# A change to a kernel

A Trainium2 kernel in Tile for eight cores. Each change is traced through the code before it is run; then its result is given, and at the end why.

## The inputs

From the reference program:

~~~python
kernel_name = 'mk_flamingo_gated_d1_seqx_r8_c86733'
~~~

The reference program's inputs, by name, type and shape, before any split over the cores:

~~~text
x: bfloat16 [32, 56, 128]
ctx_768: bfloat16 [32, 1500, 96]
g_xattn: bfloat16 [1]
g_ffn: bfloat16 [1]
L0_xattn_Wq: bfloat16 [128, 128]
L0_xattn_bq: bfloat16 [128]
L0_xattn_Wk: bfloat16 [96, 128]
L0_xattn_bk: bfloat16 [128]
L0_xattn_Wv: bfloat16 [96, 128]
L0_xattn_bv: bfloat16 [128]
L0_xattn_Wo: bfloat16 [128, 128]
L0_xattn_bo: bfloat16 [128]
L0_ffn_Wg: bfloat16 [128, 8]
L0_ffn_bg: bfloat16 [8]
L0_ffn_W1: bfloat16 [8, 128, 512]
L0_ffn_b1: bfloat16 [8, 512]
L0_ffn_W2: bfloat16 [8, 512, 128]
L0_ffn_b2: bfloat16 [8, 128]
~~~

## The kernel

This version passes the check below.

~~~python
import contextlib
import numpy as np
import concourse.bass as bass
import concourse.tile as tile
from concourse import mybir
BF = mybir.dt.bfloat16
F32 = mybir.dt.float32
I32 = mybir.dt.int32
ALU = mybir.AluOpType
ACT = mybir.ActivationFunctionType
AX = mybir.AxisListType
NB, NQ, KC, NCH, D, CD, E, HID = 4, 56, 125, 12, 128, 96, 8, 512
NG, N = 2, 112
EPS_LN = 1e-5
EPS_G = 1e-12
SAFE = 80.0
def input_shard_spec():
    return {
        "x": (("core_a", "core_b", "hbm"), None, None),
        "ctx_768": (("core_a", "core_b", "hbm"), None, None),
    }
def kernel(tc, ins, outs):
    nc = tc.nc
    with contextlib.ExitStack() as st:
        _body(tc, nc, ins, outs[0], st)
def _body(tc, nc, ins, out, st):
    x, ctx = ins["x"], ins["ctx_768"]
    const = st.enter_context(tc.sbuf_pool(name="const", bufs=1))
    work = st.enter_context(tc.sbuf_pool(name="work", bufs=2))
    ppool = st.enter_context(tc.sbuf_pool(name="ppool", bufs=5))
    ps_s = st.enter_context(tc.psum_pool(name="ps_s", bufs=2))
    ps_a = st.enter_context(tc.psum_pool(name="ps_a", bufs=1))
    ps_m = st.enter_context(tc.psum_pool(name="ps_m", bufs=1))
    def s_tile():
        return ps_s.tile([128, 3, 512], F32, name="sps")
    def m_tile(dt=F32):
        return ps_m.tile([128, 512 if dt == F32 else 1024], dt, name="mps")
    def ld(name, shape, src, eng, dt=BF, slow=False):
        t = const.tile(shape, dt, name=name)
        eng.dma_start(out=t[:], in_=src, allow_slow_non_contiguous=slow)
        return t
    def row(v):
        return v.rearrange("(o p) -> o p", o=1)
    def col(v):
        return v.rearrange("(p o) -> p o", o=1)
    sp, aq = nc.sync, nc.scalar
    hp = np.arange(128) // 8
    m4 = (hp[:, None] % 4 == np.arange(4)[None]).astype(np.float32)
    m16 = (hp[:, None] == np.arange(16)[None]).astype(np.float32)
    s12 = np.zeros((128, 2), np.float32)
    s12[1:, 0] = 1.0
    s12[0, 1] = 1.0
    cst = nc.inline_tensor(np.concatenate([m4, s12, m16], 1))
    def ctxsrc(b):
        return ctx[b].rearrange("(p c) d -> p c d", c=NCH)
    xs = [const.tile([N, D], BF, name=f"x{g}") for g in range(NG)]
    ctxs = [const.tile([KC, NCH, CD], BF, name=f"ctx{b}") for b in range(NB)]
    def ldx(g):
        sp.dma_start(out=xs[g][:], in_=x[2 * g:2 * g + 2, :, :].rearrange("b q d -> (b q) d"))
    ldx(0)
    sp.dma_start(out=ctxs[0][:, 0:6, :], in_=ctxsrc(0)[:, 0:6, :])
    wk = ld("wk", [CD, D], ins["L0_xattn_Wk"][:, :], aq)
    wq = ld("wq", [D, D], ins["L0_xattn_Wq"][:, :], aq)
    nc.scalar.preload_act_table(ACT.Exp)
    cf = ld("cf", [128, 22], cst[:], aq, dt=F32)
    bq = ld("bq", [D, 1], col(ins["L0_xattn_bq"]), aq, slow=True)
    wv = ld("wv", [CD, D], ins["L0_xattn_Wv"][:, :], aq)
    sp.dma_start(out=ctxs[0][:, 6:12, :], in_=ctxsrc(0)[:, 6:12, :])
    sp.dma_start(out=ctxs[1][:], in_=ctxsrc(1))
    ldx(1)
    gxf = const.tile([128, 2], BF, name="gxf")
    sp.dma_start(out=gxf[:, 0:1], in_=row(ins["g_xattn"]).to_broadcast([128, 1]), allow_slow_non_contiguous=True)
    sp.dma_start(out=gxf[:, 1:2], in_=row(ins["g_ffn"]).to_broadcast([128, 1]), allow_slow_non_contiguous=True)
    for b in (2, 3):
        sp.dma_start(out=ctxs[b][:], in_=ctxsrc(b))
    wo = ld("wo", [D, D], ins["L0_xattn_Wo"][:, :], sp)
    bv = ld("bv", [D, 1], col(ins["L0_xattn_bv"]), sp, slow=True)
    bo = ld("bo", [1, D], row(ins["L0_xattn_bo"]), sp)
    w1 = ld("w1", [D, E, HID], ins["L0_ffn_W1"].rearrange("e d h -> d e h"), sp)
    w1b = ld("w1b", [D, E, HID], ins["L0_ffn_W1"][:, 0, :].unsqueeze(0).to_broadcast([D, E, HID]), sp)
    w2 = ld("w2", [128, E, 4, D], ins["L0_ffn_W2"].rearrange("e (p j) d -> p e j d", j=4), sp)
    wg = ld("wg", [D, E], ins["L0_ffn_Wg"][:, :], sp)
    bg = ld("bg", [1, E], row(ins["L0_ffn_bg"]), sp)
    b2 = ld("b2", [1, E, D], ins["L0_ffn_b2"][:, :].unsqueeze(0), sp)
    mask4, mask16 = cf[:, 0:4], cf[:, 6:22]
    wz = const.tile([128, 512], BF, name="wz")
    nc.vector.memset(wz[:], 0.0)
    ident = const.tile([128, 128], BF, name="ident")
    nc.gpsimd.memset(ident[:], 1.0)
    nc.gpsimd.affine_select(out=ident[:], in_=ident[:], compare_op=ALU.is_equal, fill=0.0, base=0,
                            pattern=[[-1, 128]], channel_multiplier=1)
    nhalf = const.tile([128, 1], F32, name="nhalf")
    nc.gpsimd.memset(nhalf[:], -0.5)
    ones = const.tile([128, 128], BF, name="ones")
    nc.gpsimd.memset(ones[:], 1.0)
    ee = const.tile([128, 8], F32, name="ee")
    nc.gpsimd.memset(ee[:], float(np.e))
    kT = [const.tile([128, NCH, KC], BF, name=f"kT{b}") for b in range(NB)]
    vv = [const.tile([KC, NCH, D], BF, name=f"v{b}") for b in range(NB)]
    wp = m_tile()
    for _ in range(6):
        nc.tensor.matmul(wp[:], lhsT=wz[:, 0:128], rhs=wz[:], start=True, stop=True)
    def layernorm(src, tag):
        stt = work.tile([N, 6], F32, name=f"bst{tag}")
        mv = work.tile([N, 2], F32, name=f"mv{tag}")
        rs = work.tile([N, 1], F32, name=f"rs{tag}")
        xn = work.tile([N, D], BF, name=f"xn{tag}")
        nc.vector.bn_stats(stt[:], src[:])
        nc.vector.bn_aggr(mv[:], stt[:])
        nc.vector.tensor_scalar(rs[:], mv[:, 1:2], EPS_LN, None, op0=ALU.add)
        nc.gpsimd.tensor_tensor(rs[:], rs[:], nhalf[:N, :], op=ALU.pow)
        nc.vector.tensor_scalar(xn[:], src[:], mv[:, 0:1], rs[:], op0=ALU.subtract, op1=ALU.mult)
        return xn
    qs = const.tile([128, NB, NQ], BF, name="qs")
    OT = [const.tile([128, N], BF, name=f"OT{g}") for g in range(NG)]
    OTs = const.tile([128, NQ], BF, name="OTs")
    nc.gpsimd.memset(OTs[:], 0.0)
    qbd = {}
    qx = {}
    def queries_a(g):
        xn = layernorm(xs[g], f"a{g}")
        tp = m_tile(BF)
        nc.tensor.transpose(tp[:, 0:N], xn[:], ident[:N, :N])
        xnT = work.tile([128, N], BF, name=f"xnTa{g}")
        nc.vector.tensor_copy(xnT[:], tp[:, 0:N])
        qx[g] = xnT
    def queries_b(g):
        xnT = qx[g]
        qp = m_tile()
        nc.tensor.matmul(qp[:, 0:N], lhsT=wq[:], rhs=xnT[:], start=True, stop=True)
        nc.vector.tensor_scalar(qs[:, 2 * g:2 * g + 2, :].rearrange("p b q -> p (b q)"), qp[:, 0:N], bq[:],
                                float(8 ** -0.5), op0=ALU.add, op1=ALU.mult)
    def blockdiag(b):
        qb = const.tile([128, 4, NQ], BF, name=f"qbd{b}")
        nc.vector.tensor_tensor(qb[:], qs[:, b, :].unsqueeze(1).to_broadcast([128, 4, NQ]),
                                mask4.unsqueeze(2).to_broadcast([128, 4, NQ]), op=ALU.mult)
        qbd[b] = qb[:].rearrange("p h n -> p (h n)")
    cTs = {}
    def kv_piece(b, kind, h, early=False):
        if b not in cTs:
            cTs[b] = work.tile([CD, NCH, KC], BF, name="cT")
        cT = cTs[b]
        copy = nc.scalar.copy if early else nc.vector.tensor_copy
        if kind == "T":
            tp = s_tile()[:].rearrange("p a b -> p (a b)").bitcast(BF) if early else m_tile(BF)
            tpv = tp[:, 0:768].rearrange("p (c k) -> p c k", c=6)
            for c in range(6):
                nc.tensor.transpose(tpv[:CD, c, 0:KC], ctxs[b][:, 6 * h + c, :], ident[:KC, :KC])
            copy(cT[:, 6 * h:6 * h + 6, :], tpv[:CD, :, 0:KC])
            return
        c0 = 4 * h
        if kind == "K":
            kp = s_tile()[:, 0, :] if early else m_tile()
            nc.tensor.matmul(kp[:, 0:500], lhsT=wk[:], rhs=cT[:, c0:c0 + 4, :].rearrange("p c k -> p (c k)"),
                             start=True, stop=True)
            copy(kT[b][:, c0:c0 + 4, :].rearrange("p c k -> p (c k)"), kp[:, 0:500])
        else:
            vp = m_tile()
            for c in range(4):
                nc.tensor.matmul(vp[:KC, c * D:(c + 1) * D], lhsT=cT[:, c0 + c, :], rhs=wv[:], start=True, stop=True)
            nc.vector.tensor_copy(vv[b][:, c0:c0 + 4, :].rearrange("p c d -> p (c d)"), vp[:KC, :])
    banks = [(pr, r) for pr in range(6) for r in range(4)]
    sq, pq = {}, {}
    accs = {}
    def QK(U):
        b, u = divmod(U, 8)
        t = s_tile()
        for cc in range(2):
            for i, (pr, r) in enumerate(banks[3 * u:3 * u + 3]):
                nc.tensor.matmul(t[:KC, i, 224 * cc:224 * cc + 224], lhsT=kT[b][32 * r:32 * r + 32, 2 * pr + cc, :],
                                 rhs=qbd[b][32 * r:32 * r + 32, :], start=(cc == 0), stop=(cc == 1),
                                 skip_group_check=True, tile_position=(32 * r, 0))
        sq[U] = t
    def EXP(U):
        p = ppool.tile([KC, 3, 448], BF, name="p")
        nc.scalar.activation(p[:], sq.pop(U)[:KC, :, 0:448], ACT.Exp)
        pq[U] = p
    def AV(b, pr):
        if pr == 0:
            accs[b] = ps_a.tile([128, 512], F32, name="acc")
        acc = accs[b]
        for part in range(2):
            for cc in range(2):
                c = 2 * pr + cc
                for r in range(4):
                    u, i = divmod(4 * pr + r, 3)
                    lhsT = vv[b][:, c, 32 * r:32 * r + 32] if part == 0 else ones[:KC, 0:32]
                    nc.tensor.matmul(acc[32 * r:32 * r + 32, 224 * part:224 * part + 224], lhsT=lhsT,
                                     rhs=pq[8 * b + u][:, i, 224 * cc:224 * cc + 224], start=(c == 0 and part == 0),
                                     stop=(c == NCH - 1), skip_group_check=True, tile_position=(0, 32 * r))
    flag = const.tile([128, 1], I32, name="flag")
    def post(b):
        acc = accs[b]
        o = OT[b // 2][:, NQ * (b % 2):NQ * (b % 2) + NQ]
        tm = work.tile([128, 2, 4, NQ], F32, name="tm")
        nc.vector.tensor_tensor(tm[:], acc[:, 0:448].rearrange("p (s h q) -> p s h q", s=2, h=4),
                                mask4.unsqueeze(1).unsqueeze(3).to_broadcast([128, 2, 4, NQ]), op=ALU.mult)
        rd = work.tile([128, 2, NQ], F32, name="rd")
        nc.vector.tensor_reduce(rd[:], tm[:].rearrange("p s h q -> p s q h"), axis=AX.X, op=ALU.add)
        rc = work.tile([128, NQ], F32, name="rc")
        nc.vector.reciprocal(rc[:], rd[:, 1, :])
        nc.vector.tensor_tensor(o, rd[:, 0, :], rc[:], op=ALU.mult)
    kab = const.tile([128, NB], F32, name="kab")
    def kmax(b):
        nc.vector.tensor_reduce(kab[:, b:b + 1], kT[b][:].rearrange("p c k -> p (c k)"), axis=AX.X, op=ALU.max,
                                apply_absolute_value=True)
    def bound():
        qab = work.tile([128, NB], F32, name="qab")
        nc.vector.tensor_reduce(qab[:], qs[:], axis=AX.X, op=ALU.max, apply_absolute_value=True)
        nc.vector.tensor_tensor(qab[:], qab[:], kab[:], op=ALU.mult)
        bx = work.tile([128, NB, 16], BF, name="bx")
        nc.vector.tensor_tensor(bx[:], qab[:].unsqueeze(2).to_broadcast([128, NB, 16]),
                                mask16.unsqueeze(1).to_broadcast([128, NB, 16]), op=ALU.mult)
        bp = m_tile()
        nc.tensor.matmul(bp[:, 0:64], lhsT=ones[:], rhs=bx[:].rearrange("p b h -> p (b h)"), start=True, stop=True)
        ok = work.tile([128, 64], F32, name="ok")
        nc.vector.tensor_scalar(ok[:], bp[:, 0:64], SAFE, None, op0=ALU.is_le)
        om = work.tile([128, 1], F32, name="om")
        nc.vector.tensor_reduce(om[:], ok[:], axis=AX.X, op=ALU.min)
        nc.vector.tensor_scalar(flag[:], om[:], -1.0, 1.0, op0=ALU.mult, op1=ALU.add)
    def exact_attention():
        for b in range(NB):
            acc = m_tile()
            for r in range(4):
                for hf in range(2):
                    t = s_tile()
                    for i in range(3):
                        nc.tensor.matmul(t[:N, i, 0:500], lhsT=qbd[b][32 * r:32 * r + 32, N * hf:N * hf + N],
                                         rhs=kT[b][32 * r:32 * r + 32, 4 * i:4 * i + 4, :].rearrange("p c k -> p (c k)"),
                                         start=True, stop=True, tile_position=(32 * r, 0))
                    nm = work.tile([N, 1], F32, name="nm")
                    nc.vector.tensor_reduce(nm[:], t[:N, :, 0:500], axis=AX.XY, op=ALU.max, negate=True)
                    p = work.tile([N, 3, 500], BF, name="pe")
                    sm = work.tile([N, 1], F32, name="sme")
                    nc.scalar.activation(p[:], t[:N, :, 0:500], ACT.Exp, bias=nm[:], accum_out=sm[:])
                    nc.vector.reciprocal(sm[:], sm[:])
                    nc.vector.tensor_scalar(p[:], p[:], sm[:], None, op0=ALU.mult)
                    tp = s_tile()[:].rearrange("p a b -> p (a b)").bitcast(BF).rearrange("p (a b) -> p a b", a=3)
                    pf = p[:].rearrange("p a k -> p (a k)")
                    for c in range(NCH):
                        nc.tensor.transpose(tp[:KC, c // 4, N * (c % 4):N * (c % 4) + N], pf[:, KC * c:KC * c + KC],
                                            ident[:N, :N])
                    pT = work.tile([KC, 3, 4 * N], BF, name="pT")
                    nc.vector.tensor_copy(pT[:], tp[:KC, :, 0:4 * N])
                    for c in range(NCH):
                        nc.tensor.matmul(acc[32 * r:32 * r + 32, N * hf:N * hf + N], lhsT=vv[b][:, c, 32 * r:32 * r + 32],
                                         rhs=pT[:, c // 4, N * (c % 4):N * (c % 4) + N], start=(c == 0 and hf == 0),
                                         stop=(c == NCH - 1), skip_group_check=True, tile_position=(0, 32 * r))
            tm = work.tile([128, 4, NQ], F32, name="tme")
            nc.vector.tensor_tensor(tm[:], acc[:, 0:224].rearrange("p (h q) -> p h q", h=4),
                                    mask4.unsqueeze(2).to_broadcast([128, 4, NQ]), op=ALU.mult)
            o = OTs[:] if b == 3 else OT[b // 2][:, NQ * (b % 2):NQ * (b % 2) + NQ]
            with nc.allow_low_precision("one nonzero term per sum"):
                nc.vector.tensor_reduce(o, tm[:].rearrange("p h q -> p q h"), axis=AX.X, op=ALU.add)
    tg = const.tile([128, 2], F32, name="tg")
    tgx, tgf = tg[:, 0:1], tg[:, 1:2]
    xb = {}
    def residual_bias():
        bvb = const.tile([128, 128], BF, name="bvb")
        nc.gpsimd.tensor_copy(bvb[:], bv[:].to_broadcast([128, 128]))
        bps = m_tile()
        nc.tensor.matmul(bps[:, 0:D], lhsT=bvb[:], rhs=wo[:], start=True, stop=False)
        nc.tensor.matmul(bps[:, 0:D], lhsT=ones[0:1, :], rhs=bo[:], start=False, stop=True)
        btg = const.tile([128, D], F32, name="btg")
        nc.vector.tensor_scalar(btg[:], bps[:, 0:D], tgx, None, op0=ALU.mult)
        for g in range(NG):
            xb[g] = const.tile([N, D], F32, name=f"xb{g}")
            nc.gpsimd.tensor_tensor(xb[g][:], xs[g][:], btg[:N, :], op=ALU.add)
    def w1_prep(e0, e1):
        for e in range(e0, e1):
            nc.gpsimd.tensor_tensor(w1[:, e, :], w1[:, e, :], w1b[:, e, :], op=ALU.subtract)
        if e1 == E:
            sp.dma_start(out=w1[0:1, :, :], in_=ins["L0_ffn_b1"][:, :].unsqueeze(0))
    S = [dict() for _ in range(NG)]
    def ffn_norm(g):
        s = S[g]
        ap = m_tile()
        nc.tensor.matmul(ap[:N, 0:D], lhsT=OT[g][:], rhs=wo[:], start=True, stop=True)
        x2 = const.tile([N, D], F32, name=f"x2{g}")
        nc.vector.scalar_tensor_tensor(x2[:], ap[:N, 0:D], tgx[:N, :], xb[g][:], op0=ALU.mult, op1=ALU.add)
        s["xn"], s["y"] = layernorm(x2, f"f{g}"), x2
    def ffn_transpose(g):
        s = S[g]
        xn = s["xn"]
        tp = m_tile(BF)
        nc.tensor.transpose(tp[:, 0:N], xn[:], ident[:N, :N])
        s["xf"] = const.tile([128, N], BF, name=f"xf{g}")
        nc.vector.tensor_scalar(s["xf"][:], tp[:, 0:N], cf[:, 4:5], cf[:, 5:6], op0=ALU.mult, op1=ALU.add)
        s["xg"] = const.tile([128, N], BF, name=f"xg{g}")
        nc.vector.tensor_copy(s["xg"][:], tp[:, 0:N])
    def ffn_gate(g):
        s = S[g]
        gp = m_tile()
        nc.tensor.matmul(gp[:N, 0:8], lhsT=s["xg"][:], rhs=wg[:], start=True, stop=False, skip_group_check=True)
        nc.tensor.matmul(gp[:N, 0:8], lhsT=ones[0:1, 0:N], rhs=bg[:], start=False, stop=True, skip_group_check=True)
        w = lambda nm, k=8: work.tile([N, k], F32, name=f"{nm}{g}")
        L, mx, mk, ex, em, sm, dn = w("L"), w("mx"), w("mk"), w("ex"), w("em"), w("sm", 2), w("dn", 1)
        nc.vector.tensor_copy(L[:], gp[:N, 0:8])
        nc.vector.max(mx[:], L[:])
        nc.vector.tensor_scalar(ex[:], L[:], mx[:, 0:1], None, op0=ALU.subtract)
        nc.gpsimd.tensor_tensor(ex[:], ee[:N, :], ex[:], op=ALU.pow)
        nc.vector.tensor_scalar(mk[:], L[:], mx[:, 1:2], None, op0=ALU.is_ge)
        nc.vector.tensor_tensor(em[:], ex[:], mk[:], op=ALU.mult)
        nc.vector.tensor_reduce(sm[:, 0:1], ex[:], axis=AX.X, op=ALU.add)
        nc.vector.tensor_reduce(sm[:, 1:2], em[:], axis=AX.X, op=ALU.add)
        nc.vector.scalar_tensor_tensor(dn[:], sm[:, 0:1], EPS_G, sm[:, 1:2], op0=ALU.mult, op1=ALU.max)
        nc.vector.reciprocal(dn[:], dn[:])
        gg = const.tile([N, 8], F32, name=f"gg{g}")
        nc.vector.tensor_scalar(gg[:], em[:], dn[:], tgf[:N, :], op0=ALU.mult, op1=ALU.mult)
        s["gg"] = gg
    def ffn_up(g, k):
        s = S[g]
        lo, hi = 12 * k, min(32, 12 * k + 12)
        t = s_tile()
        for i in range(lo, hi):
            e, jj = divmod(i, 4)
            j = i - lo
            nc.tensor.matmul(t[:, j // 4, (j % 4) * N:(j % 4) * N + N], lhsT=w1[:, e, jj:HID:4], rhs=s["xf"][:],
                             start=True, stop=True)
        a = (hi - lo) // 4
        nc.scalar.activation(s["h"][:, lo:hi, :].rearrange("p (a i) n -> p a (i n)", a=a), t[:, 0:a, 0:4 * N], ACT.Gelu)
    def ffn_down(g, e):
        s = S[g]
        ep = m_tile() if e % 2 else ps_a.tile([128, 512], F32, name="acc")
        for jj in range(4):
            nc.tensor.matmul(ep[:N, 0:D], lhsT=s["h"][:, 4 * e + jj, :], rhs=w2[:, e, jj, :], start=(jj == 0), stop=False)
        nc.tensor.matmul(ep[:N, 0:D], lhsT=ones[0:1, 0:N], rhs=b2[:, e, :], start=False, stop=True)
        dst = s["yo"] if e == E - 1 else s["y"]
        nc.vector.scalar_tensor_tensor(dst[:], ep[:N, 0:D], s["gg"][:, e:e + 1], s["y"][:], op0=ALU.mult, op1=ALU.add)
    for g in range(NG):
        S[g]["h"] = const.tile([128, 32, N], BF, name=f"h{g}")
        S[g]["yo"] = const.tile([N, D], BF, name=f"yo{g}")
        S[g]["every"] = const.tile([N, 8, D], BF, name=f"every{g}")
    def gather(g):
        ev = S[g]["every"]
        with tc.collective(replica_groups=[list(range(8))], shared_outs=[ev[:]], sems=1) as cc:
            (recv,) = cc.sems
            inc = cc.remote_dma_broadcast_einops(ev[:], S[g]["yo"][:], remote_sem=recv, repeat="R p f -> S p R f")
            cc.wait_inc(recv, inc, acquire=[ev[:]])
        dst = out.rearrange("(r b) q d -> r b q d", r=8)[:, 2 * g:2 * g + 2, :, :].rearrange("r b q d -> (b q) r d")
        sp.dma_start(out=dst, in_=ev[:])
    def P(b, ks):
        return [lambda k=k: kv_piece(b, k[0], int(k[1])) for k in ks.split()]
    fill = {U: [] for U in range(32)}
    fill[0] += P(0, "K2")
    fill[1] += P(0, "V1") + [lambda: nc.scalar.activation(tg[:], gxf[:], ACT.Tanh), lambda: blockdiag(1)]
    fill[2] += P(0, "V2")
    fill[3] += [lambda: queries_a(1), lambda: kmax(0)]
    for b in range(1, 4):
        for i, ks in enumerate(("T0", "K0", "T1", "K1", "K2 V0", "V1", "", "V2")):
            fill[8 * b - 4 + i] += P(b, ks)
        fill[8 * b + 2] += [lambda b=b: kmax(b)]
    fill[10] += [lambda: queries_b(1)]
    fill[11] += [lambda: blockdiag(2)]
    fill[8] += [lambda: w1_prep(0, 4)]
    fill[12] += [lambda: w1_prep(4, 8)]
    fill[18] += [residual_bias]
    fill[20] += [lambda: blockdiag(3)]
    fill[26] += [bound]
    fill[28] += [lambda: ffn_norm(0)]
    fill[29] += [lambda: ffn_transpose(0)]
    fill[30] += [lambda: ffn_gate(0)]
    IF_AT = 28
    with tc.manual_schedule(engines={mybir.EngineType.PE}):
        queries_a(0)
        kv_piece(0, "T", 0, early=True)
        kv_piece(0, "K", 0, early=True)
        queries_b(0)
        blockdiag(0)
        QK(0)
        QK(1)
        kv_piece(0, "T", 1)
        kv_piece(0, "K", 1)
        kv_piece(0, "V", 0)
        for U in range(32):
            EXP(U)
            if U + 2 < 32:
                QK(U + 2)
            if U % 4:
                AV(U // 8, 3 * (U % 8 // 4) + U % 4 - 1)
            if U % 8 == 7:
                post(U // 8)
            for f in fill.get(U, []):
                f()
            if U == 30:
                ffn_up(0, 0)
        ffn_norm(1)
        ffn_up(0, 1)
        ffn_down(0, 0)
        ffn_transpose(1)
        ffn_up(0, 2)
        ffn_down(0, 1)
        ffn_gate(1)
        ffn_down(0, 2)
        ffn_up(1, 0)
        for e in range(3, 6):
            ffn_down(0, e)
        ffn_up(1, 1)
        for e in range(6, 8):
            ffn_down(0, e)
        gather(0)
        for e in range(0, 3):
            ffn_down(1, e)
        ffn_up(1, 2)
        for e in range(3, E):
            ffn_down(1, e)
    gather(1)
~~~

## The check

Each version is built for the chip and then run in the instruction-level simulator with its race detector on. The run must end, and the outputs must be finite and agree with the reference within bounds. A version can fail by a data race, a semaphore race, a deadlock, NaN or inf, wrong values, a read of memory that it has not written, or a refusal by the build. The simulator fills memory that was never written with NaN and refuses most reads of bytes that still belong to an earlier tile. Tile gives a tile its slot at its first write; tiles of one tag take their slots in the order in which the code first writes them, while other ready work may be reordered; a deadlock over slots is found when the kernel is built.

## Change 1, to the kernel above

~~~diff
--- before.py
+++ after.py
@@ -35,6 +35,8 @@
         return ps_s.tile([128, 3, 512], F32, name="sps")
     def m_tile(dt=F32):
         return ps_m.tile([128, 512 if dt == F32 else 1024], dt, name="mps")
+    def a_tile(dt=F32):
+        return ps_a.tile([128, 512 if dt == F32 else 1024], dt, name="acc")
     def ld(name, shape, src, eng, dt=BF, slow=False):
         t = const.tile(shape, dt, name=name)
         eng.dma_start(out=t[:], in_=src, allow_slow_non_contiguous=slow)
@@ -50,7 +52,7 @@
     s12 = np.zeros((128, 2), np.float32)
     s12[1:, 0] = 1.0
     s12[0, 1] = 1.0
-    cst = nc.inline_tensor(np.concatenate([m4, s12, m16], 1))
+    cst = nc.inline_tensor(np.concatenate([m4, s12, m16, m4 * np.float32(8 ** -0.5)], 1))
     def ctxsrc(b):
         return ctx[b].rearrange("(p c) d -> p c d", c=NCH)
     xs = [const.tile([N, D], BF, name=f"x{g}") for g in range(NG)]
@@ -62,10 +64,10 @@
     wk = ld("wk", [CD, D], ins["L0_xattn_Wk"][:, :], aq)
     wq = ld("wq", [D, D], ins["L0_xattn_Wq"][:, :], aq)
     nc.scalar.preload_act_table(ACT.Exp)
-    cf = ld("cf", [128, 22], cst[:], aq, dt=F32)
-    bq = ld("bq", [D, 1], col(ins["L0_xattn_bq"]), aq, slow=True)
-    wv = ld("wv", [CD, D], ins["L0_xattn_Wv"][:, :], aq)
+    bq = ld("bq", [1, D], row(ins["L0_xattn_bq"]), sp)
+    cf = ld("cf", [128, 26], cst[:], aq, dt=F32)
     sp.dma_start(out=ctxs[0][:, 6:12, :], in_=ctxsrc(0)[:, 6:12, :])
+    wv = ld("wv", [CD, D], ins["L0_xattn_Wv"][:, :], sp)
     sp.dma_start(out=ctxs[1][:], in_=ctxsrc(1))
     ldx(1)
     gxf = const.tile([128, 2], BF, name="gxf")
@@ -82,7 +84,7 @@
     wg = ld("wg", [D, E], ins["L0_ffn_Wg"][:, :], sp)
     bg = ld("bg", [1, E], row(ins["L0_ffn_bg"]), sp)
     b2 = ld("b2", [1, E, D], ins["L0_ffn_b2"][:, :].unsqueeze(0), sp)
-    mask4, mask16 = cf[:, 0:4], cf[:, 6:22]
+    mask4, mask16, mask4s = cf[:, 0:4], cf[:, 6:22], cf[:, 22:26]
     wz = const.tile([128, 512], BF, name="wz")
     nc.vector.memset(wz[:], 0.0)
     ident = const.tile([128, 128], BF, name="ident")
@@ -97,9 +99,6 @@
     nc.gpsimd.memset(ee[:], float(np.e))
     kT = [const.tile([128, NCH, KC], BF, name=f"kT{b}") for b in range(NB)]
     vv = [const.tile([KC, NCH, D], BF, name=f"v{b}") for b in range(NB)]
-    wp = m_tile()
-    for _ in range(6):
-        nc.tensor.matmul(wp[:], lhsT=wz[:, 0:128], rhs=wz[:], start=True, stop=True)
     def layernorm(src, tag):
         stt = work.tile([N, 6], F32, name=f"bst{tag}")
         mv = work.tile([N, 2], F32, name=f"mv{tag}")
@@ -111,54 +110,52 @@
         nc.gpsimd.tensor_tensor(rs[:], rs[:], nhalf[:N, :], op=ALU.pow)
         nc.vector.tensor_scalar(xn[:], src[:], mv[:, 0:1], rs[:], op0=ALU.subtract, op1=ALU.mult)
         return xn
-    qs = const.tile([128, NB, NQ], BF, name="qs")
+    qab = const.tile([128, NB], F32, name="qab")
     OT = [const.tile([128, N], BF, name=f"OT{g}") for g in range(NG)]
     OTs = const.tile([128, NQ], BF, name="OTs")
     nc.gpsimd.memset(OTs[:], 0.0)
-    qbd = {}
-    qx = {}
-    def queries_a(g):
+    qbd, qx, qp = {}, {}, {}
+    def queries_a(g, new=m_tile):
         xn = layernorm(xs[g], f"a{g}")
-        tp = m_tile(BF)
+        tp = new(BF)
         nc.tensor.transpose(tp[:, 0:N], xn[:], ident[:N, :N])
-        xnT = work.tile([128, N], BF, name=f"xnTa{g}")
-        nc.vector.tensor_copy(xnT[:], tp[:, 0:N])
-        qx[g] = xnT
-    def queries_b(g):
-        xnT = qx[g]
-        qp = m_tile()
-        nc.tensor.matmul(qp[:, 0:N], lhsT=wq[:], rhs=xnT[:], start=True, stop=True)
-        nc.vector.tensor_scalar(qs[:, 2 * g:2 * g + 2, :].rearrange("p b q -> p (b q)"), qp[:, 0:N], bq[:],
-                                float(8 ** -0.5), op0=ALU.add, op1=ALU.mult)
+        qx[g] = work.tile([128, N], BF, name=f"xnTa{g}")
+        nc.vector.tensor_copy(qx[g][:], tp[:, 0:N])
+    def queries_b(g, new=m_tile):
+        qp[g] = new()
+        nc.tensor.matmul(qp[g][:, 0:N], lhsT=bq[:], rhs=ones[0:1, 0:N], start=True, stop=False)
+        nc.tensor.matmul(qp[g][:, 0:N], lhsT=wq[:], rhs=qx[g][:], start=False, stop=True)
+        for b in (2 * g, 2 * g + 1):
+            blockdiag(b)
     def blockdiag(b):
         qb = const.tile([128, 4, NQ], BF, name=f"qbd{b}")
-        nc.vector.tensor_tensor(qb[:], qs[:, b, :].unsqueeze(1).to_broadcast([128, 4, NQ]),
-                                mask4.unsqueeze(2).to_broadcast([128, 4, NQ]), op=ALU.mult)
+        o = NQ * (b % 2)
+        nc.vector.tensor_tensor(qb[:], qp[b // 2][:, o:o + NQ].unsqueeze(1).to_broadcast([128, 4, NQ]),
+                                mask4s.unsqueeze(2).to_broadcast([128, 4, NQ]), op=ALU.mult)
         qbd[b] = qb[:].rearrange("p h n -> p (h n)")
     cTs = {}
-    def kv_piece(b, kind, h, early=False):
+    def kv_piece(b, kind, c0, c1, tile=None, act=False):
+        n = c1 - c0
         if b not in cTs:
             cTs[b] = work.tile([CD, NCH, KC], BF, name="cT")
         cT = cTs[b]
-        copy = nc.scalar.copy if early else nc.vector.tensor_copy
+        copy = nc.scalar.copy if act else nc.vector.tensor_copy
         if kind == "T":
-            tp = s_tile()[:].rearrange("p a b -> p (a b)").bitcast(BF) if early else m_tile(BF)
-            tpv = tp[:, 0:768].rearrange("p (c k) -> p c k", c=6)
-            for c in range(6):
-                nc.tensor.transpose(tpv[:CD, c, 0:KC], ctxs[b][:, 6 * h + c, :], ident[:KC, :KC])
-            copy(cT[:, 6 * h:6 * h + 6, :], tpv[:CD, :, 0:KC])
-            return
-        c0 = 4 * h
-        if kind == "K":
-            kp = s_tile()[:, 0, :] if early else m_tile()
-            nc.tensor.matmul(kp[:, 0:500], lhsT=wk[:], rhs=cT[:, c0:c0 + 4, :].rearrange("p c k -> p (c k)"),
+            tp = m_tile(BF)[:, :] if tile is None else tile.bitcast(BF)
+            tpv = tp[:, 0:128 * n].rearrange("p (c k) -> p c k", c=n)
+            for c in range(n):
+                nc.tensor.transpose(tpv[:CD, c, 0:KC], ctxs[b][:, c0 + c, :], ident[:KC, :KC])
+            copy(cT[:, c0:c1, :], tpv[:CD, :, 0:KC])
+        elif kind == "K":
+            kp = m_tile()[:, :] if tile is None else tile
+            nc.tensor.matmul(kp[:, 0:KC * n], lhsT=wk[:], rhs=cT[:, c0:c1, :].rearrange("p c k -> p (c k)"),
                              start=True, stop=True)
-            copy(kT[b][:, c0:c0 + 4, :].rearrange("p c k -> p (c k)"), kp[:, 0:500])
+            copy(kT[b][:, c0:c1, :].rearrange("p c k -> p (c k)"), kp[:, 0:KC * n])
         else:
             vp = m_tile()
-            for c in range(4):
+            for c in range(n):
                 nc.tensor.matmul(vp[:KC, c * D:(c + 1) * D], lhsT=cT[:, c0 + c, :], rhs=wv[:], start=True, stop=True)
-            nc.vector.tensor_copy(vv[b][:, c0:c0 + 4, :].rearrange("p c d -> p (c d)"), vp[:KC, :])
+            copy(vv[b][:, c0:c1, :].rearrange("p c d -> p (c d)"), vp[:KC, :])
     banks = [(pr, r) for pr in range(6) for r in range(4)]
     sq, pq = {}, {}
     accs = {}
@@ -177,7 +174,7 @@
         pq[U] = p
     def AV(b, pr):
         if pr == 0:
-            accs[b] = ps_a.tile([128, 512], F32, name="acc")
+            accs[b] = a_tile()
         acc = accs[b]
         for part in range(2):
             for cc in range(2):
@@ -204,9 +201,8 @@
     def kmax(b):
         nc.vector.tensor_reduce(kab[:, b:b + 1], kT[b][:].rearrange("p c k -> p (c k)"), axis=AX.X, op=ALU.max,
                                 apply_absolute_value=True)
+        nc.vector.tensor_reduce(qab[:, b:b + 1], qbd[b], axis=AX.X, op=ALU.max, apply_absolute_value=True)
     def bound():
-        qab = work.tile([128, NB], F32, name="qab")
-        nc.vector.tensor_reduce(qab[:], qs[:], axis=AX.X, op=ALU.max, apply_absolute_value=True)
         nc.vector.tensor_tensor(qab[:], qab[:], kab[:], op=ALU.mult)
         bx = work.tile([128, NB, 16], BF, name="bx")
         nc.vector.tensor_tensor(bx[:], qab[:].unsqueeze(2).to_broadcast([128, NB, 16]),
@@ -300,6 +296,10 @@
         nc.vector.tensor_scalar(ex[:], L[:], mx[:, 0:1], None, op0=ALU.subtract)
         nc.gpsimd.tensor_tensor(ex[:], ee[:N, :], ex[:], op=ALU.pow)
         nc.vector.tensor_scalar(mk[:], L[:], mx[:, 1:2], None, op0=ALU.is_ge)
+        s["gt"] = ex, em, mk, sm, dn
+    def ffn_gate_b(g):
+        s = S[g]
+        ex, em, mk, sm, dn = s["gt"]
         nc.vector.tensor_tensor(em[:], ex[:], mk[:], op=ALU.mult)
         nc.vector.tensor_reduce(sm[:, 0:1], ex[:], axis=AX.X, op=ALU.add)
         nc.vector.tensor_reduce(sm[:, 1:2], em[:], axis=AX.X, op=ALU.add)
@@ -321,7 +321,7 @@
         nc.scalar.activation(s["h"][:, lo:hi, :].rearrange("p (a i) n -> p a (i n)", a=a), t[:, 0:a, 0:4 * N], ACT.Gelu)
     def ffn_down(g, e):
         s = S[g]
-        ep = m_tile() if e % 2 else ps_a.tile([128, 512], F32, name="acc")
+        ep = m_tile() if e % 2 else a_tile()
         for jj in range(4):
             nc.tensor.matmul(ep[:N, 0:D], lhsT=s["h"][:, 4 * e + jj, :], rhs=w2[:, e, jj, :], start=(jj == 0), stop=False)
         nc.tensor.matmul(ep[:N, 0:D], lhsT=ones[0:1, 0:N], rhs=b2[:, e, :], start=False, stop=True)
@@ -339,39 +339,45 @@
             cc.wait_inc(recv, inc, acquire=[ev[:]])
         dst = out.rearrange("(r b) q d -> r b q d", r=8)[:, 2 * g:2 * g + 2, :, :].rearrange("r b q d -> (b q) r d")
         sp.dma_start(out=dst, in_=ev[:])
-    def P(b, ks):
-        return [lambda k=k: kv_piece(b, k[0], int(k[1])) for k in ks.split()]
+    def P(b, *ks):
+        return [lambda k=k: kv_piece(b, k[0], k[1], k[2]) for k in ks]
     fill = {U: [] for U in range(32)}
-    fill[0] += P(0, "K2")
-    fill[1] += P(0, "V1") + [lambda: nc.scalar.activation(tg[:], gxf[:], ACT.Tanh), lambda: blockdiag(1)]
-    fill[2] += P(0, "V2")
-    fill[3] += [lambda: queries_a(1), lambda: kmax(0)]
+    fill[0] += P(0, ("T", 6, 12)) + P(0, ("K", 4, 8))
+    fill[1] += P(0, ("K", 8, 12))
+    fill[2] += P(0, ("V", 4, 8)) + [lambda: nc.scalar.activation(tg[:], gxf[:], ACT.Tanh)]
+    fill[3] += P(0, ("V", 8, 12))
+    fill[4] += [lambda: kmax(0)]
     for b in range(1, 4):
-        for i, ks in enumerate(("T0", "K0", "T1", "K1", "K2 V0", "V1", "", "V2")):
-            fill[8 * b - 4 + i] += P(b, ks)
-        fill[8 * b + 2] += [lambda b=b: kmax(b)]
-    fill[10] += [lambda: queries_b(1)]
-    fill[11] += [lambda: blockdiag(2)]
+        seq = (("T", 0, 6), ("K", 0, 4), ("T", 6, 12), ("K", 4, 8), ("V", 0, 4), ("K", 8, 12), ("V", 4, 8), ("V", 8, 12))
+        for i, k in enumerate(seq):
+            fill[8 * b - 5 + i] += P(b, k)
+        fill[8 * b + 1] += [lambda b=b: kmax(b)]
+    fill[8] += [lambda: queries_a(1)]
+    fill[12] += [lambda: queries_b(1)]
     fill[8] += [lambda: w1_prep(0, 4)]
     fill[12] += [lambda: w1_prep(4, 8)]
-    fill[18] += [residual_bias]
-    fill[20] += [lambda: blockdiag(3)]
-    fill[26] += [bound]
+    fill[20] += [residual_bias]
+    fill[27] += [bound]
     fill[28] += [lambda: ffn_norm(0)]
     fill[29] += [lambda: ffn_transpose(0)]
     fill[30] += [lambda: ffn_gate(0)]
-    IF_AT = 28
-    with tc.manual_schedule(engines={mybir.EngineType.PE}):
-        queries_a(0)
-        kv_piece(0, "T", 0, early=True)
-        kv_piece(0, "K", 0, early=True)
-        queries_b(0)
-        blockdiag(0)
+    def dummy(t, n):
+        for _ in range(n):
+            nc.tensor.matmul(t[:, 2, :], lhsT=wz[:, 0:128], rhs=wz[:], start=True, stop=True)
+    ET = mybir.EngineType
+    with tc.manual_schedule(engines={ET.PE, ET.Activation, ET.DVE}):
+        t0, t1 = s_tile(), s_tile()
+        dummy(t0, 7)
+        kv_piece(0, "T", 0, 2, tile=t0[:, 0, :], act=True)
+        kv_piece(0, "T", 2, 6, tile=m_tile()[:], act=True)
+        queries_a(0, a_tile)
+        kv_piece(0, "K", 0, 2, tile=t1[:, 0, :], act=True)
+        dummy(t0, 1)
+        queries_b(0, a_tile)
         QK(0)
+        kv_piece(0, "K", 2, 4)
         QK(1)
-        kv_piece(0, "T", 1)
-        kv_piece(0, "K", 1)
-        kv_piece(0, "V", 0)
+        kv_piece(0, "V", 0, 4)
         for U in range(32):
             EXP(U)
             if U + 2 < 32:
@@ -384,6 +390,7 @@
                 f()
             if U == 30:
                 ffn_up(0, 0)
+                ffn_gate_b(0)
         ffn_norm(1)
         ffn_up(0, 1)
         ffn_down(0, 0)
@@ -393,8 +400,10 @@
         ffn_gate(1)
         ffn_down(0, 2)
         ffn_up(1, 0)
-        for e in range(3, 6):
-            ffn_down(0, e)
+        ffn_down(0, 3)
+        ffn_down(0, 4)
+        ffn_gate_b(1)
+        ffn_down(0, 5)
         ffn_up(1, 1)
         for e in range(6, 8):
             ffn_down(0, e)
~~~

### Trace

1. The hunks, in order.
   - `a_tile` is a helper on the `acc` tag of `ps_a` (one slot, one bank).
   - `cst` and `cf` grow from 22 to 26 columns; `mask4s` is `cf[:, 22:26]`.
   - `bq` becomes a `[1, D]` row on the sync queue; `wv` moves to the sync queue.
   - The `wp` warm-up is removed, and `qs` with it; `qab` becomes a const tile.
   - `queries_a` and `queries_b` take a tile maker; the block diagonal reads PSUM `qp`.
   - `kv_piece` takes a chunk range, an optional tile and `act`.
   - `kmax` fills `qab`. `ffn_gate` is split into two parts.
   - The `fill` table is redrawn, with `IF_AT` dropped.
   - The prologue is rewritten with `dummy`, `t0` and `t1`; the manual schedule now covers PE, Activation and DVE.
   - The tail moves `ffn_gate_b(1)`.

2. Constants. `m4` gives 4 columns, `s12` 2, `m16` 16 and the scaled mask 4, which is 26. The old columns keep their places, so `cf[:, 4:5]`, `cf[:, 5:6]` and `cf[:, 6:22]` still name the same data. `mask4s` comes from the same load. Nothing is shifted.

3. Queries. `lhsT=bq[:]` is `[1, 128]` and `rhs=ones[0:1, 0:N]` is `[1, 112]`, so the first matmul puts the bias in every column, with `start=True`. The `wq` matmul then accumulates with `start=False, stop=True` into the same columns. `blockdiag` multiplies by `mask4s`, which holds 8 ** -0.5 on the head's rows, giving (q + bias) times the scale, as before. It has one PSUM input and one SBUF input; the Trainium skill's PSUM page allows VectorE at most one tensor input from PSUM. The arithmetic closes.

4. The single `acc` slot. Its first users are the transpose in `queries_a(0, a_tile)`, then `qp[0]`, then `accs[0]` at U = 1. The transpose tile's last reader is the copy to `qx[0]`, which precedes the matmul that reads `qx[0]`. The last readers of `qp[0]` are `blockdiag(0)` and `blockdiag(1)`, both called inside `queries_b`. `accs[0]` is first written after them. Does any cycle form? No reader of an older tile comes after a newer tile's first write in the code order.

5. The two `ps_s` slots. `t0` is first written by `dummy(t0, 7)` in bank 2, `t1` by the `K` piece 0–2 in its bank 0. `QK(0)` takes the third tile and needs `t0` or `t1` released; the last access to `t0` is `dummy(t0, 1)`, earlier on PE. `QK(1)` needs the other released too; the last access to `t1` is the ScalarE copy into `kT[0][:, 0:2, :]`, also earlier. There is no slot deadlock here. The `T` piece 0–2 views `t0[:, 0, :]` as 1024 bf16 elements and uses 256; piece 2–6 uses 512 of an `m_tile`. Both fit.

6. Who writes `kT[0]` before each `QK` reads it? Before the loop, the `K` calls are `kv_piece(0, "K", 0, 2, ...)` and `kv_piece(0, "K", 2, 4)`. They fill chunks 0–3. The removed prologue had `K` pieces 0 and 1, which filled chunks 0–7.
   - `QK(0)`: `banks[0:3]` is pr 0, r 0–2, so chunks 0 and 1. Written.
   - `QK(1)`: `banks[3:6]` is (0,3), (1,0), (1,1), so chunks 0–3. Written.
   - `QK(2)`: `banks[6:9]` is (1,2), (1,3), (2,0). For (2,0), `2 * pr + cc` is 4 and 5, on partitions 0–31.
   
   In the loop at U = 0 the order is `EXP(0)`, then `if U + 2 < 32: QK(U + 2)`, which is `QK(2)`, and only then `for f in fill.get(U, [])`. The piece that writes chunks 4–7 is in `fill[0] += P(0, ("T", 6, 12)) + P(0, ("K", 4, 8))`. So `QK(2)` is traced before any write of `kT[0][:, 4:6, :]`.

7. Can the scheduler put the write first? Dependencies follow the code order, so the later copy into chunks 4–7 is ordered after the read. PE is under the manual schedule, and the matmuls of the `K` piece also follow `QK(2)` on that queue. Does another line write those bytes? `kT` is only a const allocation with no memset, and its only writer is the `K` branch of `kv_piece`. Its slot has no earlier tile, since const uses one buffer per name. The bytes are therefore unwritten when the stationary operand `kT[0][0:32, 4, :]` is loaded.

8. What that yields. The memory holds NaN at those bytes. The first event is the read of never-written bytes, before any NaN.

9. The other trips.
   - `QK(3)` at U = 1 uses chunks 4 and 5, after `fill[0]`.
   - `QK(5)` at U = 3 uses chunks 6–9, with 8–11 written in `fill[1]`.
   - For b = 1 the pieces sit at U = 3 to 10: `QK(8)` at U = 6 follows `K` 0–4 at 4, `QK(10)` at U = 8 follows `K` 4–8 at 6, and `QK(13)` at U = 11 follows `K` 8–12 at 8.
   - `AV(0, 2)` at U = 3 follows `V` 4–8 in `fill[2]`.
   
   Only the prologue's steady-state lead is missing.

10. The remaining places. `kmax(0)` at U = 4 follows all `K` pieces of batch 0, and `kmax(2)` at U = 17 follows `queries_b(1)` at U = 12. `QK(16)` at U = 14 has `qbd[2]`. `ffn_gate_b(0)` runs after the fill of U = 30, which ran `ffn_gate(0)`; `gg` for group 0 exists before `ffn_down(0, 0)`. `ffn_gate_b(1)` precedes every `ffn_down(1, ...)`. These close.

11. Weighing. The slots, the accumulation groups and the new operands hold. The fault of step 6 is fixed by program order and occurs on every schedule, on the first loop trip: `QK(2)` reads chunks 4 and 5 of `kT[0]` before they are written. The forecast is a failure by a read of never-written memory, with NaN as the next most likely label for the same event.

Verdict before the run: it reads memory that it has not written, or goes out of bounds (chance of passing: 3 in 100).

### Result

The version read memory that it had not written, or went out of bounds.

~~~text
concourse.bass_interp.WorkerFailure: Worker process crashed during simulation: 1 (exit code 1), 2 (exit code 1), 3 (exit code 1), 4 (exit code 1), 5 (exit code 1), 6 (exit code 1), 7 (exit code 1), 8 (exit code 1)
Worker 1 raised RuntimeError: Attempt to read data for sbuf tensor kT0_169 (id: 32) accessed memory that's uninitialized
(The other workers' errors are in this exception's `raised`, and on stderr.)
~~~

## Trying a fix

Step 6 found this: `kT0_169` in the message is `kT[0]`, and the uninitialized read is likely `QK(2)` on chunks 4 and 5. Chunks 2 to 5 fit one piece of 500 columns, using only the transposes already done; the later pieces then cover 6 to 11.

~~~diff
--- before.py
+++ after.py
@@ -343,6 +343,6 @@
         return [lambda k=k: kv_piece(b, k[0], k[1], k[2]) for k in ks]
     fill = {U: [] for U in range(32)}
-    fill[0] += P(0, ("T", 6, 12)) + P(0, ("K", 4, 8))
-    fill[1] += P(0, ("K", 8, 12))
+    fill[0] += P(0, ("T", 6, 12)) + P(0, ("K", 6, 10))
+    fill[1] += P(0, ("K", 10, 12))
     fill[2] += P(0, ("V", 4, 8)) + [lambda: nc.scalar.activation(tg[:], gxf[:], ACT.Tanh)]
     fill[3] += P(0, ("V", 8, 12))
@@ -376,5 +376,5 @@
         queries_b(0, a_tile)
         QK(0)
-        kv_piece(0, "K", 2, 4)
+        kv_piece(0, "K", 2, 6)
         QK(1)
         kv_piece(0, "V", 0, 4)
~~~

Chunks 0 to 5 are written before `QK(2)`, 6 to 9 at U = 0 before `QK(4)`, and 10 and 11 at U = 1 before `QK(6)`. Each piece has at most 500 columns, inside one bank, and no tile is added. The remaining risk is a second fault in the rewritten prologue or in the three engines' manual order, which the early stop could have hidden. Chance of passing: 87 in 100.

The patched version passed the check.

The run confirms that the patched order reads no unwritten `kT[0]` bytes and that the outputs agree; it was not run on a chip. The patch cures the fault and keeps the redrawn table except for the chunk ranges of two `K` pieces of batch 0. `QK(1)` and `QK(2)` now stand behind a wider `K` piece, on PE and through its VectorE copy. By code order, a separate piece for chunks 4 and 5, placed after `QK(1)` and before the loop, would also do (not run); neither hunk was tested alone.

## Why change 1 failed

The rule that decides the case is code order: the bytes of a tile must be written earlier in the code than they are read, because the dependencies that Tile draws follow that order. Inside a trip, `QK(U + 2)` stands before the fill list, so the fill list of U = 0 is too late for `QK(2)`.

The old prologue protected the same loop order: its `K` pieces 0 and 1 filled chunks 0 to 7.

A chip would be harmed by the code's own order: it would use leftover bytes as keys for batch 0, giving wrong scores (not run).

The trace in hindsight. Steps 6 and 7 decided the case and hold: the lead that the prologue leaves is too short for `QK(2)`, and no other line writes those bytes or can come first.

Recounted: 26 columns of `cst`, the `banks` slices of steps 6 and 9, pieces for b = 1 at U = 3 to 10, and `AV(0, 2)` at U = 3 all hold. `QK(2)` is the only early read of `kT[0]`.

The failing run bears out step 8's order, the uninitialized read before any NaN. It names the tensor but not the chunk, which rests on the code. That run reached the simulator, so the build found no deadlock over slots, as steps 4 and 5 say. The bias accumulation of step 3 is kept in the patched version, whose outputs agree with the reference.

To carry over. When a change moves or narrows the writes that feed a loop's reads, in the prologue or inside the trips, list the bytes that each read takes and check that all of them are written earlier in code order, counting the order inside the trip as well.
